# Output phase and GRU gate phase reworked: recurrent gate products start before the layer-1 sweep ends, the residual add moves to the tensor engine, and final row normalisation is shared by VectorE and ScalarE

A Trainium2 kernel in raw Bass, reviewed for correctness before it was run.

## The reference

~~~python
import numpy as np
import jax
import jax.numpy as jnp
def _softmax(x, axis=-1):
    return jax.nn.softmax(x, axis=axis)
def _gelu(x):
    return jax.nn.gelu(x, approximate=True)
def _silu(x):
    return jax.nn.silu(x)
def _sigmoid(x):
    return jax.nn.sigmoid(x)
def _layernorm(x, axis=-1, eps=1e-05):
    m = jnp.mean(x, axis=axis, keepdims=True)
    v = jnp.var(x, axis=axis, keepdims=True)
    return (x - m) / jnp.sqrt(v + eps)
def _scatter_add(tgt, idx, src, axis=0):
    return tgt.at[idx].add(src)
def _segment_sum(src, seg, n):
    return jax.ops.segment_sum(src, seg, n)
kernel_name = 'mk_gnn_resnorm_d2_gnn_r8_ef6e15'
def setup_inputs(seed: int=0):
    np.random.seed(seed)
    _w = jnp.asarray
    def _rec_inputs():
        import jax
        import jax.numpy as jnp
        _gk = jax.random.key(seed)
        x = -0.000202 + 1 * jax.random.normal(jax.random.fold_in(_gk, 1), (6250, 128), jnp.float32)
        _s = jax.random.randint(jax.random.fold_in(_gk, 2), (100000,), 0, 6250, jnp.int32)
        _d = jax.random.randint(jax.random.fold_in(_gk, 3), (100000,), 0, 6250, jnp.int32)
        _loop = jnp.arange(6250, dtype=jnp.int32)
        src = jnp.concatenate([_s, _d, _loop])
        dst = jnp.concatenate([_d, _s, _loop])
        _o = jnp.argsort(dst, stable=True)
        src = src[_o]
        dst = dst[_o]
        edge_type_8 = jax.random.randint(jax.random.fold_in(_gk, 13), (206250,), 0, 8, jnp.int32)
        edge_weight = jax.random.uniform(jax.random.fold_in(_gk, 14), (206250,), jnp.float32, 0.0, 0.999998)
        return (x, src, dst, edge_type_8, edge_weight)
    x, src, dst, edge_type_8, edge_weight = _rec_inputs()
    def _L0_gnn_setup():
        import jax, jax.numpy as jnp
        import numpy as np
        N_NODES = 6250
        N_EDGES = 100000
        IN_DIM = 128
        OUT_DIM = 128
        NUM_RELS = 8
        key = jax.random.key(seed)
        k_feat, k_rel, k_w, k_src, k_dst, k_rt = jax.random.split(key, 6)
        feat = jax.random.normal(k_feat, (N_NODES, IN_DIM), dtype=jnp.float32)
        limit = float(np.sqrt(6.0 / (IN_DIM + OUT_DIM)))
        rel_emb = jax.random.uniform(k_rel, (NUM_RELS, IN_DIM, OUT_DIM), dtype=jnp.float32, minval=-limit, maxval=limit)
        edge_weight = jax.random.uniform(k_w, (N_EDGES,), dtype=jnp.float32)
        src = jax.random.randint(k_src, (N_EDGES,), 0, N_NODES, dtype=jnp.int32)
        dst = jax.random.randint(k_dst, (N_EDGES,), 0, N_NODES, dtype=jnp.int32)
        rel_type = jax.random.randint(k_rt, (N_EDGES,), 0, NUM_RELS, dtype=jnp.int32)
        return {'feat': feat, 'rel_emb': rel_emb, 'edge_weight': edge_weight, 'src': src, 'dst': dst, 'rel_type': rel_type}
    _L0_gnn_all = _L0_gnn_setup()
    _L0_gnn_in = {k: v for k, v in _L0_gnn_all.items() if k in ('rel_emb',)}
    del _L0_gnn_all
    def _L1_gnn_setup():
        import jax, jax.numpy as jnp
        import numpy as np
        N_NODES = 6250
        N_EDGES = 100000
        DIM = 128
        BN_EPS = 1e-05
        key = jax.random.key(seed)
        ks = jax.random.split(key, 12)
        d = DIM
        s = 1.0 / np.sqrt(d)
        x = jax.random.normal(ks[0], (N_NODES, d), dtype=jnp.float32)
        edge_index = jax.random.randint(ks[1], (2, N_EDGES), 0, N_NODES, dtype=jnp.int64)
        W_msg = jax.random.uniform(ks[2], (d, d), jnp.float32, -s, s)
        b_msg = jax.random.uniform(ks[3], (d,), jnp.float32, -s, s)
        sa = 1.0 / np.sqrt(2 * d)
        W_att = jax.random.uniform(ks[4], (2 * d, 1), jnp.float32, -sa, sa)
        b_att = jax.random.uniform(ks[5], (1,), jnp.float32, -sa, sa)
        W_ih = jax.random.uniform(ks[6], (3 * d, d), jnp.float32, -s, s)
        b_ih = jax.random.uniform(ks[7], (3 * d,), jnp.float32, -s, s)
        W_hh = jax.random.uniform(ks[8], (3 * d, d), jnp.float32, -s, s)
        b_hh = jax.random.uniform(ks[9], (3 * d,), jnp.float32, -s, s)
        gamma = jnp.ones((d,), jnp.float32)
        beta = jnp.zeros((d,), jnp.float32)
        return {'x': x, 'edge_index': edge_index, 'W_msg': W_msg, 'b_msg': b_msg, 'W_att': W_att, 'b_att': b_att, 'W_ih': W_ih, 'b_ih': b_ih, 'W_hh': W_hh, 'b_hh': b_hh, 'gamma': gamma, 'beta': beta}
    _L1_gnn_all = _L1_gnn_setup()
    _L1_gnn_in = {k: v for k, v in _L1_gnn_all.items() if k in ('W_msg', 'b_msg', 'W_att', 'b_att', 'W_ih', 'b_ih', 'W_hh', 'b_hh', 'gamma', 'beta')}
    del _L1_gnn_all
    return {'x': x, 'src': src, 'dst': dst, 'edge_type_8': edge_type_8, 'edge_weight': edge_weight, 'L0_gnn_rel_emb': _L0_gnn_in['rel_emb'], 'L1_gnn_W_msg': _L1_gnn_in['W_msg'], 'L1_gnn_b_msg': _L1_gnn_in['b_msg'], 'L1_gnn_W_att': _L1_gnn_in['W_att'], 'L1_gnn_b_att': _L1_gnn_in['b_att'], 'L1_gnn_W_ih': _L1_gnn_in['W_ih'], 'L1_gnn_b_ih': _L1_gnn_in['b_ih'], 'L1_gnn_W_hh': _L1_gnn_in['W_hh'], 'L1_gnn_b_hh': _L1_gnn_in['b_hh'], 'L1_gnn_gamma': _L1_gnn_in['gamma'], 'L1_gnn_beta': _L1_gnn_in['beta']}
def reference(x, src, dst, edge_type_8, edge_weight, L0_gnn_rel_emb, L1_gnn_W_msg, L1_gnn_b_msg, L1_gnn_W_att, L1_gnn_b_att, L1_gnn_W_ih, L1_gnn_b_ih, L1_gnn_W_hh, L1_gnn_b_hh, L1_gnn_gamma, L1_gnn_beta):
    import jax
    import jax.numpy as jnp
    def _L0_gnn_ref(feat, rel_emb, edge_weight, src, dst, rel_type):
        import jax, jax.numpy as jnp
        import numpy as np
        N_NODES = 6250
        N_EDGES = 100000
        IN_DIM = 128
        OUT_DIM = 128
        NUM_RELS = 8
        src_feat = feat[src]
        num_rels = rel_emb.shape[0]
        msg = jnp.zeros((src_feat.shape[0], rel_emb.shape[2]), dtype=src_feat.dtype)
        for r in range(num_rels):
            mask = (rel_type == r)[:, None]
            msg = msg + jnp.where(mask, src_feat @ rel_emb[r], jnp.zeros((), dtype=src_feat.dtype))
        msg = msg * edge_weight[:, None]
        return jax.ops.segment_sum(msg, dst, num_segments=feat.shape[0])
    def _L1_gnn_ref(x, edge_index, W_msg, b_msg, W_att, b_att, W_ih, b_ih, W_hh, b_hh, gamma, beta):
        import jax, jax.numpy as jnp
        import numpy as np
        N_NODES = 6250
        N_EDGES = 100000
        DIM = 128
        BN_EPS = 1e-05
        num_nodes, d = x.shape
        src = edge_index[0]
        dst = edge_index[1]
        xs = x[src]
        xd = x[dst]
        att = jax.nn.sigmoid(xs @ W_att[:d] + xd @ W_att[d:] + b_att)
        messages = (xs @ W_msg + b_msg) * att
        aggregated = jax.ops.segment_sum(messages, dst, num_segments=num_nodes)
        gi = aggregated @ W_ih.T + b_ih
        gh = x @ W_hh.T + b_hh
        i_r, i_z, i_n = jnp.split(gi, 3, axis=1)
        h_r, h_z, h_n = jnp.split(gh, 3, axis=1)
        r = jax.nn.sigmoid(i_r + h_r)
        z = jax.nn.sigmoid(i_z + h_z)
        n = jnp.tanh(i_n + r * h_n)
        h_new = (1.0 - z) * n + z * x
        mean = jnp.mean(h_new, axis=0)
        var = jnp.var(h_new, axis=0)
        return gamma * (h_new - mean) * jax.lax.rsqrt(var + BN_EPS) + beta
    edge_index = jnp.stack([src, dst])
    x = _layernorm(x + _L0_gnn_ref(x, L0_gnn_rel_emb, edge_weight, src, dst, edge_type_8), axis=-1)
    x = _layernorm(x + _L1_gnn_ref(x, edge_index, L1_gnn_W_msg, L1_gnn_b_msg, L1_gnn_W_att, L1_gnn_b_att, L1_gnn_W_ih, L1_gnn_b_ih, L1_gnn_W_hh, L1_gnn_b_hh, L1_gnn_gamma, L1_gnn_beta), axis=-1)
    return x
_drawn_inputs = setup_inputs
def setup_inputs(seed=0):
    import zlib
    import numpy as np
    out = dict(_drawn_inputs(seed))
    spreads = {'L1_gnn_gamma': (1.0, 0.2), 'L1_gnn_beta': (0.0, 0.1)}
    factors = {'L1_gnn_b_ih': 4.217, 'L1_gnn_b_hh': 5.288}
    for name, (base, spread) in spreads.items():
        noise = np.random.default_rng([zlib.crc32(name.encode()), seed]).standard_normal(out[name].shape)
        drawn = base * np.exp(spread * noise) if base else spread * noise
        out[name] = jnp.asarray(drawn.astype(out[name].dtype))
    for name, factor in factors.items():
        out[name] = (out[name] * factor).astype(out[name].dtype)
    return out
~~~

## The kernel before

This version passed the check below.

Parts that the change does not touch are left out, as marked.

~~~python
import concourse.bass as bass
from concourse import mybir
from contextlib import ExitStack
F32 = mybir.dt.float32
I32 = mybir.dt.int32
F16 = mybir.dt.float16
U32 = mybir.dt.uint32
ALU = mybir.AluOpType
ACT = mybir.ActivationFunctionType
AX = mybir.AxisListType
P = 128
NODES = 6250
FEAT = 128
RELS = 8
EDGES = 206250
EPS = 1e-5
TILES = 13
GROUP = TILES * P
GROUPS = -(-EDGES // GROUP)
LAST_EDGES = EDGES - (GROUPS - 1) * GROUP
SLOTS = 4
ROUNDS = GROUPS // SLOTS
WINDOW = 58
WINDOWS = -(-NODES // WINDOW)
BLOCKS = -(-NODES // P)
LAST_ROWS = NODES - (BLOCKS - 1) * P
PADDED = BLOCKS * P
SUM_COLS = PADDED + WINDOW
CHUNK = 448
CHUNKS = PADDED // CHUNK
MSG_ROW = FEAT + 1
MSG_ALL = FEAT + 2
PANEL = 8
PANELS = -(-GROUPS // PANEL)
LAST_PANEL = GROUPS - (PANELS - 1) * PANEL
CHUNK_BLOCKS = 7
COUNT_CHUNKS = BLOCKS // CHUNK_BLOCKS
BANK_BLOCKS = 8
BANKS = -(-BLOCKS // BANK_BLOCKS)
BANK_COLS = BANK_BLOCKS * WINDOW
PANEL_COLS = PANEL * WINDOW
TILE_WINDOW = 16
KEYS = BLOCKS * TILE_WINDOW
TILE_START = [min(max(round(P * NODES / EDGES * t) - 5, 0), WINDOW - TILE_WINDOW) for t in range(TILES)]
HOT_SLOTS = 4
WORDS = 6
ROWS_WORD = 4
COUNT_COLS = BLOCKS * WINDOW
NO_MATCH = -1.0
REL_TURN = 8
REL_TURNS = (BLOCKS - 1) // REL_TURN
BASE_TURN = 1
WORDS_TURN = 2
WORD_STORES = 4
QUAD = 4
QUAD_COLS = QUAD * P
QUADS = -(-BLOCKS // QUAD)
OUT_BATCHES = ((0, 5), (5, 10), (10, QUADS))
assert TILE_START[-1] + TILE_WINDOW == WINDOW and PANELS % 2 == 0 and COUNT_CHUNKS * CHUNK_BLOCKS == BLOCKS
assert GROUPS % WORD_STORES == 0 and REL_TURNS * REL_TURN + 1 == BLOCKS and ROUNDS * SLOTS == GROUPS and (BLOCKS - 1) % 4 == 0 and CHUNKS * CHUNK == PADDED
def build(nc, x, src, dst, edge_type, edge_weight, rel_emb, w_msg, b_msg, w_att, b_att, w_ih, b_ih,
          w_hh, b_hh, gamma, beta, out):
    ctx = ExitStack()
    with ctx:
        def sb(name, shape, dt=F32):
            return ctx.enter_context(nc.sbuf_tensor(name, shape, dt))
        def sem(name):
            return ctx.enter_context(nc.semaphore(name))
        rel_table = nc.dram_tensor("rel_table", (NODES, RELS * FEAT), F32, kind="Internal").ap()
        rel_table_rows = rel_table.rearrange("n (r f) -> (n r) f", r=RELS)
        count_table = nc.dram_tensor("count_table", (GROUPS, P, COUNT_COLS), F16, kind="Internal").ap()
        edge_table = nc.dram_tensor("edge_table", (P, GROUPS * WORDS * TILES), I32, kind="Internal").ap()
        msg_table = nc.dram_tensor("msg_table", (NODES, MSG_ROW), F32, kind="Internal").ap()
        ident = sb("ident", [P, P])
        ones = sb("ones", [P, P])
        window_iota_i = sb("window_iota_i", [P, WINDOW], I32)
# ... lines 77 to 84 left out
        att_dst_rep = sb("att_dst_rep", [P, P])
        w_ih_t = sb("w_ih_t", [P, 3, P])
        w_hh_t = sb("w_hh_t", [P, 3, P])
        b_ih_c = sb("b_ih_c", [P, 3])
        b_hh_c = sb("b_hh_c", [P, 3])
        gate_bias = sb("gate_bias", [P, 2])
        gamma_c = sb("gamma_c", [P, 1])
        beta_c = sb("beta_c", [P, 1])
        node_space = sb("node_space", [P, PADDED + SUM_COLS])
        nodes_t = node_space[:, 0:PADDED]
        sums_t = node_space[:, PADDED:]
        att_rows = sb("att_rows", [P, SUM_COLS])
        row_space = sb("row_space", [P, BLOCKS * MSG_ALL])
        node_rows = row_space[:, 0:PADDED]
        msg_rows = row_space[:, :].rearrange("p (b m) -> p b m", b=BLOCKS)
        stage_space = sb("stage_space", [P, COUNT_CHUNKS * CHUNK_BLOCKS * PANEL_COLS // 2])
# ... lines 101 to 149 left out
        psum = ctx.enter_context(nc.psum_tensor("psum", [P, 8, 512], F32))
# ... lines 151 to 202 left out
        panel_added = sem("panel_added")
        sweep_done = [sem(f"sweep_done{layer}") for layer in range(2)]
        x_pads_clear = sem("x_pads_clear")
        x_rows_here = sem("x_rows_here")
        sums_turned = sem("sums_turned")
        rows_added = sem("rows_added")
        row_stats = sem("row_stats")
        norm_step = [sem(f"norm_step{n}") for n in range(1 + len(OUT_BATCHES))]
        std_ready = [sem(f"std_ready{n}") for n in range(1 + len(OUT_BATCHES))]
        x1_rows_ready = sem("x1_rows_ready")
        x1_turned = sem("x1_turned")
        x1_copied = sem("x1_copied")
        msg_mm = sem("msg_mm")
        msg_biased = sem("msg_biased")
        msg_stored = [sem(f"msg_stored{s}") for s in range(4)]
        att_mm = sem("att_mm")
        att_copied = sem("att_copied")
        att_end_clear = sem("att_end_clear")
        gates_mm = sem("gates_mm")
        rz_ready = sem("rz_ready")
        n_input = sem("n_input")
        n_step = sem("n_step")
        n_ready = sem("n_ready")
        h_step = sem("h_step")
        h_ready = sem("h_ready")
        h_stats = sem("h_stats")
        bn_step = sem("bn_step")
        bn_std = sem("bn_std")
        bn_ready = sem("bn_ready")
        y_scaled = sem("y_scaled")
        y_added = sem("y_added")
        y_turned = sem("y_turned")
        y_copied = sem("y_copied")
        y_stats = sem("y_stats")
        out_ready = sem("out_ready")
        out_stored = sem("out_stored")
        block = ctx.enter_context(nc.Block())
        def bank_width(c):
            return min(BANK_BLOCKS, BLOCKS - c * BANK_BLOCKS) * WINDOW
        def over_blocks(engine, body):
            with engine.Fori(0, (BLOCKS - 1) // 4) as r:
                for s in range(4):
                    body(r * 4 + s, r, s)
            body(BLOCKS - 1, (BLOCKS - 1) // 4, 0)
        def quad_blocks(q):
            return range(q * QUAD, min((q + 1) * QUAD, BLOCKS))
        def quad_cols(q):
            return slice(q * QUAD_COLS, min((q + 1) * QUAD_COLS, PADDED))
        def quad_width(q):
            return len(quad_blocks(q)) * P
        def quad_rows(array, q):
            rows = array[q * QUAD_COLS:min((q + 1) * QUAD_COLS, NODES), :]
            blocks = len(quad_blocks(q))
            return rows.rearrange("(b p) f -> p b f", b=blocks), P if blocks > 1 else LAST_ROWS
        def rel_turns(engine, body, first, end):
            with engine.Fori(first, end) as turn:
                for s in range(REL_TURN):
                    body(turn * REL_TURN + s, turn, s)
        def load_edges(engine, to, array, here):
            full = (GROUPS - 1) * GROUP
            engine.dma_start(to[0:GROUPS - 1, :],
                             array[0:full].rearrange("(g e) -> g e", e=GROUP)).then_inc(here, 16)
            engine.dma_start(to[GROUPS - 1:GROUPS, 0:LAST_EDGES],
                             array[full:EDGES].rearrange("(g e) -> g e", g=1)).then_inc(here, 16)
        def msg_block(i):
            return row_space[:, columns(i, MSG_ALL)]
        def columns(i, width):
            return slice(i * width, (i + 1) * width) if isinstance(i, int) else bass.ds(i * width, width)
        def by_case(engine, windows_fit, every):
            case_value = engine.value_load(case_i[0:1, 0:1], min_val=0, max_val=1)
            with engine.If(case_value < 1):
                windows_fit()
            with engine.Else():
                every()
        def over_panels(engine, body):
# ... lines 278 to 282 left out
        WORD_COLS = WORDS * TILES
        def load_words(sp, g, s, here):
            sp.dma_start(words[:, s, :, :].rearrange("p w t -> p (w t)"),
                         edge_table[:, columns(g, WORD_COLS)]).then_inc(here, 16)
        @block.sync
        def _(sp):
            def load_x(turn, half):
                first = turn * REL_TURN + half * 4
                sp.wait_ge(x_turned, first + 4)
                sp.dma_start(x_slots[:, half * 4:half * 4 + 4, :],
                             x[bass.ds(first * P, 4 * P), :].rearrange("(b p) f -> p b f", b=4))\
# ... lines 294 to 309 left out
            for s in range(REL_TURN):
                if s == 4:
                    sp.wait_ge(x_turned, BLOCKS - 4)
                    sp.dma_start(x_slots[0:LAST_ROWS, 0, :], x[(BLOCKS - 1) * P:NODES, :])\
                      .then_inc(x_here[0], 16)
                store_rows((REL_TURNS - 1) * REL_TURN + s, REL_TURNS - 1, s)
            store_rows(BLOCKS - 1, REL_TURNS, 0)
            sp.wait_ge(words_stored, 16 * WORD_STORES)
            def words_layer0():
                with sp.Fori(0, ROUNDS) as r:
                    for s in range(SLOTS):
                        g = r * SLOTS + s
                        sp.wait_ge(one_window.added, g + 1)
                        load_words(sp, g, s, one_window.words_here[s])
            def words_all(layer):
                sems = all_windows[layer]
                def run():
                    with sp.Fori(0, GROUPS) as g:
                        sp.wait_ge(sems.added, g * WINDOWS + 1)
                        load_words(sp, g, 0, sems.words_here[0])
                return run
            by_case(sp, words_layer0, words_all(0))
            def counts_layer1():
                for s in range(2):
                    sp.wait_ge(counts_stored[s], 16 * (2 * ROUNDS + 1))
                def load_counts(k, turn, parity, groups):
                    for c in range(COUNT_CHUNKS):
                        sp.wait_ge(factors_ready, k * BLOCKS + (c + 1) * CHUNK_BLOCKS)
                        cols = slice(c * CHUNK_BLOCKS * WINDOW, (c + 1) * CHUNK_BLOCKS * WINDOW)
                        counts_from = count_table[bass.ds(k * PANEL, groups), :, cols]
                        sp.dma_start(counts[:, c, 0:groups, :], counts_from.rearrange("g p n -> p g n"))\
                          .then_inc(counts_here[c], 16)
                over_panels(sp, load_counts)
            def tables_layer1():
                sp.wait_ge(msg_biased, QUADS + 2)
                def store_messages(i, r, s):
                    rows = LAST_ROWS if isinstance(i, int) and i == BLOCKS - 1 else P
                    sp.dma_start(msg_table[bass.ds(i * P, rows), :], msg_block(i)[0:rows, 0:MSG_ROW])\
                      .then_inc(msg_stored[s], 16)
                over_blocks(sp, store_messages)
                words_all(1)()
            by_case(sp, counts_layer1, tables_layer1)
            for q in range(QUADS):
                sp.wait_ge(out_ready, q + 1)
                to, partitions = quad_rows(out, q)
                sp.dma_start(to, node_rows[0:partitions, quad_cols(q)].rearrange("p (b f) -> p b f", f=FEAT))\
                  .then_inc(out_stored, 16)
            sp.wait_ge(out_stored, 16 * QUADS)
        @block.gpsimd
        def _(pool):
            pool.memset(ident[:, :], 0.0).then_inc(ident_made, 1)
            pool.memset(ones[:, :], 1.0).then_inc(consts_made, 1)
            pool.memset(eps[:, :], EPS).then_inc(consts_made, 1)
            pool.wait_ge(ident_made, 1)
            pool.affine_select(out=ident[:, :], in_=ident[:, :], compare_op=ALU.not_equal, fill=1.0,
                               base=0, pattern=[[-1, P]], channel_multiplier=1).then_inc(ident_made, 1)
            for t in range(TILES):
                last = pool.memset(tile_starts[:, t:t + 1], float(TILE_START[t]))
            last.then_inc(starts_made, 1)
            pool.memset(base_row[:, :], 0).then_inc(base_clear, 1)
            pool.wait_ge(pads_set, 5)
            load_edges(pool, raw_src.bitcast(I32), src, raw_here)
# ... lines 372 to 382 left out
            pool.dma_start(w_hh_rows[:, :, :], w_hh.rearrange("(g p) f -> p g f", p=P)).then_inc(weights_here, 16)
            pool.dma_start(b_ih_c[:, :], b_ih.rearrange("(g p) -> p g", p=P), allow_slow_non_contiguous=True).then_inc(weights_here, 16)
            pool.dma_start(b_hh_c[:, :], b_hh.rearrange("(g p) -> p g", p=P), allow_slow_non_contiguous=True).then_inc(weights_here, 16)
            pool.dma_start(gamma_c[:, :], gamma.rearrange("(p a) -> p a", a=1)).then_inc(weights_here, 16)
            pool.dma_start(beta_c[:, :], beta.rearrange("(p a) -> p a", a=1)).then_inc(weights_here, 16)
# ... lines 388 to 401 left out
            pool.wait_ge(words_stored, 16 * WORD_STORES)
            pool.memset(sums_t[:, :], 0.0).then_inc(sums_clear, 1)
            def gather_group(table, width, plane, s, rows_here):
                pool.sem_inc(gathers_begun, 1)
# ... lines 406 to 423 left out
            for s in range(4):
                pool.wait_ge(rel_stored[s], 16 * ((BLOCKS - 1) // 4 + (2 if s == 0 else 1)))
            pool.wait_ge(base_ready, 1)
            pool.wait_ge(consts_cast, 3)
            by_case(pool, gather_layer0, gather_all(0, rel_table_rows, FEAT))
            pool.wait_ge(rows_added, QUADS + 4)
            pool.memset(sums_t[:, :], 0.0).then_inc(sums_clear, 1)
            def q_windows():
                def fill(k, turn, parity, groups):
# ... lines 433 to 442 left out
            def gather_messages():
                for s in range(4):
                    pool.wait_ge(msg_stored[s], 16 * ((BLOCKS - 1) // 4 + (2 if s == 0 else 1)))
                gather_all(1, msg_table, MSG_ROW)()
            by_case(pool, q_windows, gather_messages)
        @block.scalar
        def _(act):
# ... lines 450 to 505 left out
            act.dma_start(x_rows[:, 0:last_quad].rearrange("p (b f) -> p b f", f=FEAT),
                          x[0:last_quad, :].rearrange("(b p) f -> p b f", p=P)).then_inc(x_rows_here, 16)
            act.dma_start(x_rows[0:LAST_ROWS, last_quad:PADDED], x[last_quad:NODES, :]).then_inc(x_rows_here, 16)
            by_case(act, counts_layer0, nothing)
            act.drain().then_inc(sweep_done[0], 1)
            act.wait_ge(norm_step[0], 5)
            nc.scalar.activation(norm[:, 5, :], norm[:, 4, :], ACT.Sqrt, bias=eps[:, 0:1])\
              .then_inc(std_ready[0], 1)
# ... lines 514 to 517 left out
            for q in range(QUADS):
                act.wait_ge(x1_turned, q + 1)
                nc.scalar.activation(nodes_t[:, quad_cols(q)], psum[:, q % 2, 0:quad_width(q)], ACT.Copy)\
                  .then_inc(x1_copied, 1)
                if q >= 2:
# ... lines 523 to 537 left out
            def sigmoids_all():
                sems = all_windows[1]
                with act.Fori(0, GROUPS) as g:
                    with act.Fori(0, WINDOWS) as w:
                        act.wait_ge(sems.rows_here[0], (g + 1) * (16 * TILES))
                        act.wait_ge(sems.added, g * WINDOWS + w + 1)
                        for t in range(TILES):
                            last = nc.scalar.activation(
                                select[:, 0, t, :], att_rows[:, bass.ds(w * WINDOW, WINDOW)],
                                ACT.Sigmoid, bias=gathered[:, 0, t, FEAT:MSG_ROW])
                        last.then_inc(sems.sigmoids_ready, 1)
            by_case(act, sigmoids_layer1, sigmoids_all)
            def gates(j, half):
                act.wait_ge(gates_mm, j + 1)
                for gate in range(2):
                    nc.scalar.activation(gru[:, half, gate, :], psum[:, 4 * half + gate, 0:CHUNK],
                                         ACT.Sigmoid, bias=gate_bias[:, gate:gate + 1]).then_inc(rz_ready, 1)
                act.wait_ge(n_input, j + 1)
                nc.scalar.activation(gru[:, half, 3, :], gru[:, half, 2, :], ACT.Tanh, bias=b_ih_c[:, 2:3])\
                  .then_inc(n_ready, 1)
            with act.Fori(0, CHUNKS // 2) as r:
                for half in range(2):
                    gates(r * 2 + half, half)
            act.wait_ge(bn_step, 1)
            nc.scalar.activation(bn[:, 2:3], bn[:, 1:2], ACT.Sqrt, bias=eps[:, 0:1]).then_inc(bn_std, 1)
            act.wait_ge(bn_ready, 1)
            def scale_h(q):
                nc.scalar.activation(sums_t[:, quad_cols(q)], sums_t[:, quad_cols(q)], ACT.Identity,
                                     bias=bn[:, 6:7], scale=bn[:, 4:5]).then_inc(y_scaled, 1)
            def out_rows(n):
                first, end = OUT_BATCHES[n]
                blocks = slice(first * QUAD, min(end * QUAD, BLOCKS))
                act.wait_ge(norm_step[n + 1], 5)
                nc.scalar.activation(norm[:, 5, blocks], norm[:, 4, blocks], ACT.Sqrt, bias=eps[:, 0:1])\
                  .then_inc(std_ready[n + 1], 1)
                act.wait_ge(norm_step[n + 1], 7)
                for q in range(first, end):
                    for i in quad_blocks(q):
                        last = nc.scalar.activation(node_rows[:, columns(i, P)], node_rows[:, columns(i, P)],
                                                    ACT.Identity, bias=norm[:, 1, i:i + 1],
                                                    scale=norm[:, 6, i:i + 1])
                    last.then_inc(out_ready, 1)
            scale_h(0)
            scale_h(1)
            for q in range(QUADS):
                if q + 2 < QUADS:
                    scale_h(q + 2)
                act.wait_ge(y_turned, q + 1)
                nc.scalar.activation(node_rows[:, quad_cols(q)], psum[:, q % 4, 0:quad_width(q)], ACT.Copy)\
                  .then_inc(y_copied, 1)
                for n, (first, end) in enumerate(OUT_BATCHES):
                    if q == min(end + 1, QUADS - 1):
                        out_rows(n)
        @block.tensor
        def _(pe):
            pe.sem_inc(rel_mm, 2)
            pe.sem_inc(x_turned, REL_TURN)
            pe.sem_inc(one_window.summed, 2)
            pe.sem_inc(hot_used, HOT_SLOTS)
            pe.sem_inc(factors_used, CHUNK_BLOCKS)
            def turn_x(i, turn, s):
                pe.wait_ge(x_here[s // 4], (turn + 1) * 16)
                pe.wait_ge(xt_copied, i + 1)
                nc.tensor.transpose(psum[:, 2 + s % 2, 0:P], x_slots[:, s, :], ident[:, :])\
                  .then_inc(x_turned, 1)
            def multiply_x(i, turn, s):
                pe.wait_ge(xt_copied, i + 3)
                pe.wait_ge(rel_copied, i + 1)
                for half in range(2):
                    last = nc.tensor.matmul(psum[:, 4 + 2 * (s % 2) + half, :], xt_slots[:, s % 2, :],
                                            rel_w[:, 4 * half:4 * half + 4, :].rearrange("p r o -> p (r o)"),
                                            start=True, stop=True)
                last.then_inc(rel_mm, 1)
            def both(i, turn, s):
# ... lines 612 to 654 left out
            def products_layer0():
                sems = one_window
                with pe.Fori(0, ROUNDS) as r:
                    for s in range(SLOTS):
# ... lines 659 to 664 left out
                        for t in range(TILES):
                            pe.wait_ge(hot_ready, g * TILES + t + 1)
                            count_tile(t, (s * TILES + t) % HOT_SLOTS)
            def count_tile(t, slot):
                for c in range(BANKS):
                    blocks = min(BANK_BLOCKS, BLOCKS - c * BANK_BLOCKS)
# ... lines 671 to 687 left out
            def sum_all(layer):
                sems = all_windows[layer]
                def run():
                    with pe.Fori(0, GROUPS) as g:
                        with pe.Fori(0, WINDOWS) as w:
                            pe.wait_ge(sems.rows_here[0], (g + 1) * (16 * TILES))
                            pe.wait_ge(sems.select_ready, g * WINDOWS + w + 1)
                            sum_group(0, 0, 0, sems)
                return run
            by_case(pe, products_layer0, sum_all(0))
            def turn_quad(q, bank, blocks_from):
                for n, i in enumerate(quad_blocks(q)):
                    last = nc.tensor.transpose(psum[:, bank, n * P:(n + 1) * P],
                                               blocks_from[:, columns(i, P)], ident[:, :])
                return last
            pe.wait_ge(sweep_done[0], 2)
            for q in range(QUADS):
                pe.wait_ge(rows_added, q + 1)
                turn_quad(q, q % 4, sums_t).then_inc(sums_turned, 1)
            def multiply_x1(q):
                pe.wait_ge(x1_copied, q + 3)
                pe.wait_ge(msg_biased, q + 1)
                for n, i in enumerate(quad_blocks(q)):
                    last = nc.tensor.matmul(
                        psum[:, 2 + 2 * (q % 2) + n // 2, n % 2 * MSG_ALL:(n % 2 + 1) * MSG_ALL],
                        nodes_t[:, columns(i, P)], table_w[:, :], start=True, stop=True)
                last.then_inc(msg_mm, 1)
                pe.wait_ge(att_copied, q + 1)
                nc.tensor.matmul(psum[:, 6 + q % 2, 0:quad_width(q)], att_dst_rep[:, :],
                                 nodes_t[:, quad_cols(q)], start=True, stop=True).then_inc(att_mm, 1)
            pe.wait_ge(rep_ready, 1)
            for q in range(QUADS):
                pe.wait_ge(x1_rows_ready, q + 1)
                pe.wait_ge(x1_copied, q + 1)
                turn_quad(q, q % 2, node_rows).then_inc(x1_turned, 1)
                if q >= 1:
                    multiply_x1(q - 1)
            multiply_x1(QUADS - 1)
            by_case(pe, products_layer1, sum_all(1))
            pe.wait_ge(sweep_done[1], 1)
            def gate_products(j, half):
                pe.wait_ge(h_ready, j + 1)
                cols = bass.ds(j * CHUNK, CHUNK)
                for gate in range(2):
                    nc.tensor.matmul(psum[:, 4 * half + gate, 0:CHUNK], w_ih_t[:, gate, :], sums_t[:, cols],
                                     start=True, stop=False)
                    nc.tensor.matmul(psum[:, 4 * half + gate, 0:CHUNK], w_hh_t[:, gate, :], nodes_t[:, cols],
                                     start=False, stop=True)
                nc.tensor.matmul(psum[:, 4 * half + 2, 0:CHUNK], w_ih_t[:, 2, :], sums_t[:, cols],
                                 start=True, stop=True)
                nc.tensor.matmul(psum[:, 4 * half + 3, 0:CHUNK], w_hh_t[:, 2, :], nodes_t[:, cols],
                                 start=True, stop=True).then_inc(gates_mm, 1)
            with pe.Fori(0, CHUNKS // 2) as r:
                for half in range(2):
                    gate_products(r * 2 + half, half)
            for q in range(QUADS):
                pe.wait_ge(y_added, q + 1)
                pe.wait_ge(y_copied, q + 1)
                turn_quad(q, q % 4, sums_t).then_inc(y_turned, 1)
        @block.vector
        def _(dve):
            v = nc.vector
            dve.sem_inc(rows_added, 4)
            dve.sem_inc(msg_biased, 2)
            dve.sem_inc(att_copied, 2)
            dve.sem_inc(h_ready, 2)
            dve.sem_inc(y_copied, 4)
            dve.sem_inc(one_window.select_ready, 2)
            dve.sem_inc(one_window.added, SLOTS)
            dve.sem_inc(factors_ready, BLOCKS)
            dve.sem_inc(panel_added, 1)
            for layer in range(2):
                dve.sem_inc(all_windows[layer].added, 1)
            tail = slice(LAST_EDGES, GROUP)
            v.memset(x_rows[:, (QUADS - 1) * QUAD_COLS:PADDED], 0.0).then_inc(x_pads_clear, 1)
            v.memset(table_bias[:, MSG_ROW:MSG_ALL], 0.0).then_inc(bias_clear, 1)
            v.memset(raw_dst_big.bitcast(I32)[96:P, tail], 1 << 20).then_inc(pads_set, 1)
# ... lines 765 to 770 left out
            def step(*instructions):
                for instruction in instructions:
                    instruction.then_inc(prep_step, 1)
                steps[0] += len(instructions)
                dve.wait_ge(prep_step, steps[0])
            def tiles(raw):
# ... lines 777 to 790 left out
            dve.wait_ge(ident_made, 2)
            v.tensor_scalar(diag[g, 0, :], ident[g, g], group_lo, None, ALU.mult).then_inc(diag_ready, 1)
            v.tensor_scalar(diag[g, 1, :], ident[g, g], miss[g, TILES:TILES + 1], None, ALU.mult)\
             .then_inc(diag_ready, 1)
# ... lines 795 to 842 left out
            def add_window(entry, columns_from, added, done):
                base = dve.value_load(base_row[0:1, bass.ds(entry, 1)], min_val=0, max_val=NODES - 1)
                dve.wait_ge(added, done)
                to = sums_t[:, bass.ds(base, WINDOW)]
                v.tensor_add(to, to, columns_from).then_inc(added, 1)
            def layer0():
                sems = one_window
# ... lines 850 to 873 left out
            def layer1():
                v.memset(psum[:, 1, 0:PANEL_COLS], 0.0).then_inc(sums_clear, 1)
                dve.wait_ge(sums_clear, 3)
                def scale(k, turn, parity, groups):
                    for b in range(BLOCKS):
# ... lines 879 to 884 left out
                        dve.wait_ge(sigmoids_ready, (k + 2) * BLOCKS + b + 1)
                        v.tensor_mul(factor, factor, counts[:, c, 0:groups, cols]).then_inc(factors_ready, 1)
                        if b in range(3, 3 + 2 * PANEL, 2):
                            add_before(k, (b - 3) // 2, 1 - parity)
# ... lines 889 to 896 left out
            def sweep_all(layer):
                sems = all_windows[layer]
                def run():
                    with dve.Fori(0, GROUPS) as g:
                        with dve.Fori(0, WINDOWS) as w:
# ... lines 902 to 914 left out
                            to = sums_t[:, bass.ds(w * WINDOW, WINDOW)]
                            v.tensor_add(to, to, psum[:, 0, 0:WINDOW]).then_inc(sems.added, 1)
                return run
            dve.wait_ge(consts_cast, 3)
            dve.wait_ge(sums_clear, 1)
            by_case(dve, layer0, sweep_all(0))
            dve.drain().then_inc(sweep_done[0], 1)
            def quad_stats(q, done):
                for i in quad_blocks(q):
                    last = v.bn_stats(stats[:, i, :], node_rows[:, columns(i, P)])
# ... lines 925 to 934 left out
            quad_stats(QUADS - 1, row_stats)
            def normalisers(n, first, end, quads_done):
                sems = norm_step[n]
                b = slice(first * QUAD, min(end * QUAD, BLOCKS))
                dve.wait_ge(quads_done, end)
                v.tensor_add(norm[:, 1, b], stats[:, b, 1], stats[:, b, 4]).then_inc(sems, 1)
                v.tensor_sub(norm[:, 2, b], stats[:, b, 1], stats[:, b, 4]).then_inc(sems, 1)
                v.tensor_add(norm[:, 3, b], stats[:, b, 2], stats[:, b, 5]).then_inc(sems, 1)
                dve.wait_ge(sems, 3)
                v.tensor_scalar(norm[:, 0, b], norm[:, 1, b], 0.5, None, ALU.mult)
# ... lines 945 to 947 left out
                dve.wait_ge(sems, 4)
                v.tensor_add(norm[:, 4, b], norm[:, 7, b], norm[:, 3, b]).then_inc(sems, 1)
                dve.wait_ge(std_ready[n], 1)
                v.reciprocal(norm[:, 6, b], norm[:, 5, b]).then_inc(sems, 1)
                dve.wait_ge(sems, 6)
                v.scalar_tensor_tensor(norm[:, 1, b], norm[:, 0, b], -1.0, norm[:, 6, b], ALU.mult, ALU.mult)\
                 .then_inc(sems, 1)
            normalisers(0, 0, QUADS, row_stats)
            def x1_rows(q):
                for i in quad_blocks(q):
                    last = v.tensor_scalar(node_rows[:, columns(i, P)], node_rows[:, columns(i, P)],
                                           norm[:, 0, i:i + 1], norm[:, 6, i:i + 1],
                                           ALU.subtract, ALU.mult)
                last.then_inc(x1_rows_ready, 1)
            def bias_messages(q):
                dve.wait_ge(msg_mm, q + 1)
                blocks = quad_blocks(q)
                for n in range(0, len(blocks), 2):
                    pair = min(2, len(blocks) - n)
                    cols = slice(blocks[n] * MSG_ALL, (blocks[n] + pair) * MSG_ALL)
                    last = v.tensor_add(
                        row_space[:, cols].rearrange("p (b m) -> p b m", b=pair),
                        psum[:, 2 + 2 * (q % 2) + n // 2, 0:pair * MSG_ALL].rearrange("p (b m) -> p b m", b=pair),
                        table_bias[:, :].rearrange("p (b m) -> p b m", b=1).broadcast_to((P, pair, MSG_ALL)))
                last.then_inc(msg_biased, 1)
            for q in range(QUADS):
                x1_rows(q)
                if q >= 3:
                    bias_messages(q - 3)
            for q in range(QUADS - 3, QUADS):
                bias_messages(q)
            v.memset(att_rows[:, PADDED:SUM_COLS], 0.0).then_inc(att_end_clear, 1)
            dve.wait_ge(sums_clear, 2)
            by_case(dve, layer1, sweep_all(1))
            dve.drain().then_inc(sweep_done[1], 1)
            def update(j, half, valid):
                cols = bass.ds(j * CHUNK, CHUNK)
                slot = gru[:, half, :, :]
                dve.wait_ge(rz_ready, j * 2 + 2)
                v.scalar_tensor_tensor(slot[:, 4, :], psum[:, 4 * half + 3, 0:CHUNK], b_hh_c[:, 2:3],
                                       slot[:, 0, :], ALU.add, ALU.mult).then_inc(n_step, 1)
                dve.wait_ge(n_step, j + 1)
                v.tensor_add(slot[:, 2, :], slot[:, 4, :], psum[:, 4 * half + 2, 0:CHUNK]).then_inc(n_input, 1)
                dve.wait_ge(n_ready, j + 1)
                v.tensor_sub(slot[:, 5, :], nodes_t[:, cols], slot[:, 3, :]).then_inc(h_step, 1)
                dve.wait_ge(h_step, j * 2 + 1)
                v.tensor_mul(slot[:, 5, :], slot[:, 5, :], slot[:, 1, :]).then_inc(h_step, 1)
                dve.wait_ge(h_step, j * 2 + 2)
                v.tensor_add(sums_t[:, cols], slot[:, 5, :], slot[:, 3, :]).then_inc(h_ready, 1)
                dve.wait_ge(h_ready, j + 3)
                v.bn_stats(bn_stats[:, columns(j, 1), :].rearrange("p i s -> p (i s)"),
                           sums_t[:, bass.ds(j * CHUNK, valid)]).then_inc(h_stats, 1)
            with dve.Fori(0, CHUNKS // 2 - 1) as r:
                for half in range(2):
                    update(r * 2 + half, half, CHUNK)
            update(CHUNKS - 2, 0, CHUNK)
            update(CHUNKS - 1, 1, NODES - (CHUNKS - 1) * CHUNK)
            dve.wait_ge(h_stats, CHUNKS)
            v.bn_aggr(bn[:, 0:2], bn_stats[:, :, :].rearrange("p j s -> p (j s)")).then_inc(bn_step, 1)
            dve.wait_ge(bn_std, 1)
            v.reciprocal(bn[:, 3:4], bn[:, 2:3]).then_inc(bn_step, 1)
            dve.wait_ge(bn_step, 2)
            v.tensor_mul(bn[:, 4:5], bn[:, 3:4], gamma_c[:, :]).then_inc(bn_step, 1)
            dve.wait_ge(bn_step, 3)
            v.tensor_mul(bn[:, 5:6], bn[:, 0:1], bn[:, 4:5]).then_inc(bn_step, 1)
            dve.wait_ge(bn_step, 4)
            v.tensor_sub(bn[:, 6:7], beta_c[:, :], bn[:, 5:6]).then_inc(bn_ready, 1)
            def rows_stats(q):
                dve.wait_ge(y_copied, q + 5)
                quad_stats(q, y_stats)
                for n, (first, end) in enumerate(OUT_BATCHES):
                    if q == end - 1:
                        normalisers(n + 1, first, end, y_stats)
            for q in range(QUADS):
                dve.wait_ge(y_scaled, q + 1)
                v.tensor_add(sums_t[:, quad_cols(q)], sums_t[:, quad_cols(q)], nodes_t[:, quad_cols(q)])\
                 .then_inc(y_added, 1)
                if q >= 2:
                    rows_stats(q - 2)
            rows_stats(QUADS - 2)
            rows_stats(QUADS - 1)
INPUTS = ["x", "src", "dst", "edge_type_8", "edge_weight", "L0_gnn_rel_emb", "L1_gnn_W_msg",
          "L1_gnn_b_msg", "L1_gnn_W_att", "L1_gnn_b_att", "L1_gnn_W_ih", "L1_gnn_b_ih",
          "L1_gnn_W_hh", "L1_gnn_b_hh", "L1_gnn_gamma", "L1_gnn_beta"]
def kernel(**inputs):
    import numpy as np
    import concourse.bacc as bacc
    from concourse import mybir as mb
    from concourse.bass_utils import run_bass_kernel_spmd
    nc = bacc.Bacc("TRN2", target_bir_lowering=False, num_devices=1)
    arrays, args = {}, []
    for name in INPUTS:
        a = np.ascontiguousarray(inputs[name])
        arrays[f"in_{name}"] = a
        args.append(nc.dram_tensor(f"in_{name}", a.shape, mb.dt.from_np(a.dtype), kind="ExternalInput").ap())
    out = nc.dram_tensor("out", (NODES, FEAT), F32, kind="ExternalOutput").ap()
    build(nc, *args, out)
    result = run_bass_kernel_spmd(nc, [arrays], core_ids=[0])
    return result.results[0]["out"]
~~~

## The change

The change shortens the tail of the kernel. The first chunk's `w_hh` products need only `nodes_t`, so the tensor engine issues them into the upper PSUM banks before it waits for the layer-1 sweep. The residual add becomes a second accumulating identity matmul, which turns the block at the same time. The final normalisation runs in four batches, with VectorE taking the even blocks of each quad and ScalarE the odd ones, and each engine reporting to the store queue on its own semaphore.

~~~diff
--- before.py
+++ after.py
@@ -54,9 +54,9 @@
 WORD_STORES = 4
 QUAD = 4
 QUAD_COLS = QUAD * P
 QUADS = -(-BLOCKS // QUAD)
-OUT_BATCHES = ((0, 5), (5, 10), (10, QUADS))
+OUT_BATCHES = ((0, 4), (4, 8), (8, 11), (11, QUADS))
 assert TILE_START[-1] + TILE_WINDOW == WINDOW and PANELS % 2 == 0 and COUNT_CHUNKS * CHUNK_BLOCKS == BLOCKS
 assert GROUPS % WORD_STORES == 0 and REL_TURNS * REL_TURN + 1 == BLOCKS and ROUNDS * SLOTS == GROUPS and (BLOCKS - 1) % 4 == 0 and CHUNKS * CHUNK == PADDED
 def build(nc, x, src, dst, edge_type, edge_weight, rel_emb, w_msg, b_msg, w_att, b_att, w_ih, b_ih,
           w_hh, b_hh, gamma, beta, out):
@@ -229,13 +229,13 @@
         bn_step = sem("bn_step")
         bn_std = sem("bn_std")
         bn_ready = sem("bn_ready")
         y_scaled = sem("y_scaled")
-        y_added = sem("y_added")
         y_turned = sem("y_turned")
         y_copied = sem("y_copied")
         y_stats = sem("y_stats")
-        out_ready = sem("out_ready")
+        out_dve = sem("out_dve")
+        out_act = sem("out_act")
         out_stored = sem("out_stored")
         block = ctx.enter_context(nc.Block())
         def bank_width(c):
             return min(BANK_BLOCKS, BLOCKS - c * BANK_BLOCKS) * WINDOW
@@ -349,9 +349,10 @@
                 over_blocks(sp, store_messages)
                 words_all(1)()
             by_case(sp, counts_layer1, tables_layer1)
             for q in range(QUADS):
-                sp.wait_ge(out_ready, q + 1)
+                sp.wait_ge(out_dve, q + 1)
+                sp.wait_ge(out_act, q + 1)
                 to, partitions = quad_rows(out, q)
                 sp.dma_start(to, node_rows[0:partitions, quad_cols(q)].rearrange("p (b f) -> p b f", f=FEAT))\
                   .then_inc(out_stored, 16)
             sp.wait_ge(out_stored, 16 * QUADS)
@@ -555,10 +556,10 @@
                 act.wait_ge(n_input, j + 1)
                 nc.scalar.activation(gru[:, half, 3, :], gru[:, half, 2, :], ACT.Tanh, bias=b_ih_c[:, 2:3])\
                   .then_inc(n_ready, 1)
             with act.Fori(0, CHUNKS // 2) as r:
-                for half in range(2):
-                    gates(r * 2 + half, half)
+                for half in (1, 0):
+                    gates(r * 2 + 1 - half, half)
             act.wait_ge(bn_step, 1)
             nc.scalar.activation(bn[:, 2:3], bn[:, 1:2], ACT.Sqrt, bias=eps[:, 0:1]).then_inc(bn_std, 1)
             act.wait_ge(bn_ready, 1)
             def scale_h(q):
@@ -571,13 +572,16 @@
                 nc.scalar.activation(norm[:, 5, blocks], norm[:, 4, blocks], ACT.Sqrt, bias=eps[:, 0:1])\
                   .then_inc(std_ready[n + 1], 1)
                 act.wait_ge(norm_step[n + 1], 7)
                 for q in range(first, end):
-                    for i in quad_blocks(q):
+                    for i in quad_blocks(q)[1::2]:
                         last = nc.scalar.activation(node_rows[:, columns(i, P)], node_rows[:, columns(i, P)],
                                                     ACT.Identity, bias=norm[:, 1, i:i + 1],
                                                     scale=norm[:, 6, i:i + 1])
-                    last.then_inc(out_ready, 1)
+                    if len(quad_blocks(q)) > 1:
+                        last.then_inc(out_act, 1)
+                    else:
+                        act.sem_inc(out_act, 1)
             scale_h(0)
             scale_h(1)
             for q in range(QUADS):
                 if q + 2 < QUADS:
@@ -723,28 +727,34 @@
                 if q >= 1:
                     multiply_x1(q - 1)
             multiply_x1(QUADS - 1)
             by_case(pe, products_layer1, sum_all(1))
-            pe.wait_ge(sweep_done[1], 1)
-            def gate_products(j, half):
+            def gate_products(j, half, first):
                 pe.wait_ge(h_ready, j + 1)
                 cols = bass.ds(j * CHUNK, CHUNK)
+                for gate in range(3):
+                    nc.tensor.matmul(psum[:, 4 * half + gate, 0:CHUNK], w_hh_t[:, gate, :], nodes_t[:, cols],
+                                     start=True, stop=(gate == 2))
+                if first:
+                    pe.wait_ge(sweep_done[1], 1)
                 for gate in range(2):
                     nc.tensor.matmul(psum[:, 4 * half + gate, 0:CHUNK], w_ih_t[:, gate, :], sums_t[:, cols],
-                                     start=True, stop=False)
-                    nc.tensor.matmul(psum[:, 4 * half + gate, 0:CHUNK], w_hh_t[:, gate, :], nodes_t[:, cols],
                                      start=False, stop=True)
-                nc.tensor.matmul(psum[:, 4 * half + 2, 0:CHUNK], w_ih_t[:, 2, :], sums_t[:, cols],
-                                 start=True, stop=True)
-                nc.tensor.matmul(psum[:, 4 * half + 3, 0:CHUNK], w_hh_t[:, 2, :], nodes_t[:, cols],
+                nc.tensor.matmul(psum[:, 4 * half + 3, 0:CHUNK], w_ih_t[:, 2, :], sums_t[:, cols],
                                  start=True, stop=True).then_inc(gates_mm, 1)
-            with pe.Fori(0, CHUNKS // 2) as r:
-                for half in range(2):
-                    gate_products(r * 2 + half, half)
+            gate_products(0, 1, True)
+            gate_products(1, 0, False)
+            with pe.Fori(1, CHUNKS // 2) as r:
+                for half in (1, 0):
+                    gate_products(r * 2 + 1 - half, half, False)
             for q in range(QUADS):
-                pe.wait_ge(y_added, q + 1)
+                pe.wait_ge(y_scaled, q + 1)
                 pe.wait_ge(y_copied, q + 1)
-                turn_quad(q, q % 4, sums_t).then_inc(y_turned, 1)
+                for n, i in enumerate(quad_blocks(q)):
+                    to = psum[:, q % 4, n * P:(n + 1) * P]
+                    nc.tensor.matmul(to, nodes_t[:, columns(i, P)], ident[:, :], start=True, stop=False)
+                    last = nc.tensor.matmul(to, sums_t[:, columns(i, P)], ident[:, :], start=False, stop=True)
+                last.then_inc(y_turned, 1)
         @block.vector
         def _(dve):
             v = nc.vector
             dve.sem_inc(rows_added, 4)
@@ -983,12 +993,12 @@
             def update(j, half, valid):
                 cols = bass.ds(j * CHUNK, CHUNK)
                 slot = gru[:, half, :, :]
                 dve.wait_ge(rz_ready, j * 2 + 2)
-                v.scalar_tensor_tensor(slot[:, 4, :], psum[:, 4 * half + 3, 0:CHUNK], b_hh_c[:, 2:3],
+                v.scalar_tensor_tensor(slot[:, 4, :], psum[:, 4 * half + 2, 0:CHUNK], b_hh_c[:, 2:3],
                                        slot[:, 0, :], ALU.add, ALU.mult).then_inc(n_step, 1)
                 dve.wait_ge(n_step, j + 1)
-                v.tensor_add(slot[:, 2, :], slot[:, 4, :], psum[:, 4 * half + 2, 0:CHUNK]).then_inc(n_input, 1)
+                v.tensor_add(slot[:, 2, :], slot[:, 4, :], psum[:, 4 * half + 3, 0:CHUNK]).then_inc(n_input, 1)
                 dve.wait_ge(n_ready, j + 1)
                 v.tensor_sub(slot[:, 5, :], nodes_t[:, cols], slot[:, 3, :]).then_inc(h_step, 1)
                 dve.wait_ge(h_step, j * 2 + 1)
                 v.tensor_mul(slot[:, 5, :], slot[:, 5, :], slot[:, 1, :]).then_inc(h_step, 1)
@@ -997,12 +1007,12 @@
                 dve.wait_ge(h_ready, j + 3)
                 v.bn_stats(bn_stats[:, columns(j, 1), :].rearrange("p i s -> p (i s)"),
                            sums_t[:, bass.ds(j * CHUNK, valid)]).then_inc(h_stats, 1)
             with dve.Fori(0, CHUNKS // 2 - 1) as r:
-                for half in range(2):
-                    update(r * 2 + half, half, CHUNK)
-            update(CHUNKS - 2, 0, CHUNK)
-            update(CHUNKS - 1, 1, NODES - (CHUNKS - 1) * CHUNK)
+                for half in (1, 0):
+                    update(r * 2 + 1 - half, half, CHUNK)
+            update(CHUNKS - 2, 1, CHUNK)
+            update(CHUNKS - 1, 0, NODES - (CHUNKS - 1) * CHUNK)
             dve.wait_ge(h_stats, CHUNKS)
             v.bn_aggr(bn[:, 0:2], bn_stats[:, :, :].rearrange("p j s -> p (j s)")).then_inc(bn_step, 1)
             dve.wait_ge(bn_std, 1)
             v.reciprocal(bn[:, 3:4], bn[:, 2:3]).then_inc(bn_step, 1)
@@ -1011,22 +1021,20 @@
             dve.wait_ge(bn_step, 3)
             v.tensor_mul(bn[:, 5:6], bn[:, 0:1], bn[:, 4:5]).then_inc(bn_step, 1)
             dve.wait_ge(bn_step, 4)
             v.tensor_sub(bn[:, 6:7], beta_c[:, :], bn[:, 5:6]).then_inc(bn_ready, 1)
-            def rows_stats(q):
-                dve.wait_ge(y_copied, q + 5)
-                quad_stats(q, y_stats)
-                for n, (first, end) in enumerate(OUT_BATCHES):
-                    if q == end - 1:
-                        normalisers(n + 1, first, end, y_stats)
-            for q in range(QUADS):
-                dve.wait_ge(y_scaled, q + 1)
-                v.tensor_add(sums_t[:, quad_cols(q)], sums_t[:, quad_cols(q)], nodes_t[:, quad_cols(q)])\
-                 .then_inc(y_added, 1)
-                if q >= 2:
-                    rows_stats(q - 2)
-            rows_stats(QUADS - 2)
-            rows_stats(QUADS - 1)
+            for n, (first, end) in enumerate(OUT_BATCHES):
+                for q in range(first, end):
+                    dve.wait_ge(y_copied, q + 5)
+                    quad_stats(q, y_stats)
+                normalisers(n + 1, first, end, y_stats)
+                dve.wait_ge(norm_step[n + 1], 7)
+                for q in range(first, end):
+                    for i in quad_blocks(q)[::2]:
+                        last = v.tensor_scalar(node_rows[:, columns(i, P)], node_rows[:, columns(i, P)],
+                                               norm[:, 0, i:i + 1], norm[:, 6, i:i + 1],
+                                               ALU.subtract, ALU.mult)
+                    last.then_inc(out_dve, 1)
 INPUTS = ["x", "src", "dst", "edge_type_8", "edge_weight", "L0_gnn_rel_emb", "L1_gnn_W_msg",
           "L1_gnn_b_msg", "L1_gnn_W_att", "L1_gnn_b_att", "L1_gnn_W_ih", "L1_gnn_b_ih",
           "L1_gnn_W_hh", "L1_gnn_b_hh", "L1_gnn_gamma", "L1_gnn_beta"]
 def kernel(**inputs):
~~~

## The check

The check is the build for the chip, then a run in the instruction-level simulator with its race detector on. The run must end, and the outputs must be finite and agree with the reference within bounds. The ways it can end:

A. it passes
B. a data race: two accesses to the same memory (SBUF, PSUM or DRAM) that nothing orders, a PSUM bank conflict among them
C. a semaphore race: a wait that different increments can meet, or an increment or clear that is not ordered with a wait and can change what the wait sees
D. deadlock or hang: instructions wait on each other for ever, whether the build finds the cycle, the simulator stops, or the run times out
E. NaN or inf turns up in an output or on the way
F. wrong values: finite, but they differ from the reference by more than the check allows
G. a read of memory that was never written or still holds another tile's data, or an access out of bounds
H. the build refuses the kernel: no space, an operand or instruction that the hardware rules do not allow, or a check of the builder such as low-precision accumulation
I. the chip stops the program with an error

## The review, before the run

Sizes: BLOCKS = 49, QUADS = 13 (quad 12 has one block), CHUNKS = 14. The batches cover quads 0-3, 4-7, 8-10 and 11-12.

**Early gate products.** `gate_products(0, 1, True)` writes banks 4, 5 and 6 before `pe.wait_ge(sweep_done[1], 1)`. The visible sweep code uses banks 0 and 1.
- The last earlier readers of banks 4 to 6 are `bias_messages` on VectorE and the attention copies on ScalarE.
- Both precede, in program order, the sigmoids and factors that the layer-1 products consume. That part of the products is not shown, but the data dependence requires it.
- `nodes_t` is complete: `multiply_x1(12)` waits `x1_copied` for 15.
- `sums_t`, and banks 0 to 3 for chunk 1, are touched only after the sweep wait. Safe.

**Half order.** PE, ScalarE and VectorE all give even chunks half 1 and odd chunks half 0. The last two updates are (12, 1) and (13, 0). `h_ready` starts at 2, so chunk j waits for update j-2, which used the same banks. Safe.

**Accumulation groups.** Gates 0 and 1 stay open in separate banks. `h_n` is now in bank 4·half+2 and `i_n` in 4·half+3, and both VectorE reads were swapped to match. Safe.

**Residual on PE.** Each block runs a start matmul and then a stop matmul before the next block's start. A later start in the bank clears written-bits but not finished data. `nodes_t.T @ I + sums_t.T @ I` is the intended sum, and the pad columns are finite. `y_scaled` orders the read of `sums_t`; `y_copied` (4 in advance) orders reuse of banks 0 to 3. Safe.

**Batches and deadlock.** ScalarE calls `out_rows` at q = 5, 9, 12 and 12. The copies each batch needs are already done by then. `norm_step` reaches 5 before the square root and 7 before use, and `std_ready` grows with the batch list. No cycle.

**In-place rows.** VectorE takes `[::2]` and ScalarE `[1::2]`, so the blocks are disjoint. Both start after `norm_step` 7, hence after the statistics have read the rows. Safe.

**Store counts.** `out_dve` gets 13 increments, each on a VectorE instruction. `out_act` also gets 13, but not all of one kind. Quads 0 to 11 use `last.then_inc(out_act, 1)`, which fires when the activation completes. Quad 12 has no odd block, so it uses `act.sem_inc(out_act, 1)`.

This is the place that deserves the least trust. A bare semaphore increment runs on the sequencer. The Trainium skill's PSUM page says that such an instruction waits only for earlier engine instructions to be dispatched, not completed. Elsewhere this kernel uses `act.drain().then_inc(sweep_done[0], 1)` for that purpose.

In batch (11, 13), ScalarE dispatches blocks 45 and 47 and then reaches the bare increment, with no wait between.
- Before quad 11 completes, `out_act` is 11. Either the activation or the `sem_inc` can make it 12.
- SP's `sp.wait_ge(out_act, q + 1)` for q = 11 waits for 12, so either increment can meet it.
- `out_dve` does not close the gap. It covers only blocks 44 and 46, and VectorE may finish first.
- If `sem_inc` wins, the store of quad 11 reads blocks 45 and 47 while ScalarE is still writing them.

Earlier quads are protected, because the waits on `norm_step[4]` follow from a square root completing after batch 2. The `sem_inc` calls at engine start are safe because they precede every engine increment they share a count with.

The detector should name the ambiguous wait. It might instead report the overlapping read and write, or pass if it treats `sem_inc` as ordered behind the activation.

Chances: A 0.26, B 0.14, C 0.50, D 0.02, E 0.01, F 0.03, G 0.01, H 0.02, I 0.01.

Forecast: C

## The result

The version failed with a semaphore race.

~~~text
SemaphoreRace: SP (I-565) waits for semaphore $225 out_act >= 12, which can be met by Activation (I-2657) (incremented it to 12) and also by Activation (I-2658) (incremented it to 13): on hardware the wait may pass after either.
~~~

## The repair

A later version passed the same check. Against the failing version:

~~~diff
--- before.py
+++ after.py
@@ -345,19 +345,19 @@
                 def store_messages(i, r, s):
                     rows = LAST_ROWS if isinstance(i, int) and i == BLOCKS - 1 else P
                     sp.dma_start(msg_table[bass.ds(i * P, rows), :], msg_block(i)[0:rows, 0:MSG_ROW])\
                       .then_inc(msg_stored[s], 16)
                 over_blocks(sp, store_messages)
                 words_all(1)()
             by_case(sp, counts_layer1, tables_layer1)
             for q in range(QUADS):
                 sp.wait_ge(out_dve, q + 1)
-                sp.wait_ge(out_act, q + 1)
+                sp.wait_ge(out_act, min(q + 1, QUADS - 1))
                 to, partitions = quad_rows(out, q)
                 sp.dma_start(to, node_rows[0:partitions, quad_cols(q)].rearrange("p (b f) -> p b f", f=FEAT))\
                   .then_inc(out_stored, 16)
             sp.wait_ge(out_stored, 16 * QUADS)
         @block.gpsimd
         def _(pool):
             pool.memset(ident[:, :], 0.0).then_inc(ident_made, 1)
             pool.memset(ones[:, :], 1.0).then_inc(consts_made, 1)
             pool.memset(eps[:, :], EPS).then_inc(consts_made, 1)
@@ -573,20 +573,18 @@
                   .then_inc(std_ready[n + 1], 1)
                 act.wait_ge(norm_step[n + 1], 7)
                 for q in range(first, end):
                     for i in quad_blocks(q)[1::2]:
                         last = nc.scalar.activation(node_rows[:, columns(i, P)], node_rows[:, columns(i, P)],
                                                     ACT.Identity, bias=norm[:, 1, i:i + 1],
                                                     scale=norm[:, 6, i:i + 1])
                     if len(quad_blocks(q)) > 1:
                         last.then_inc(out_act, 1)
-                    else:
-                        act.sem_inc(out_act, 1)
             scale_h(0)
             scale_h(1)
             for q in range(QUADS):
                 if q + 2 < QUADS:
                     scale_h(q + 2)
                 act.wait_ge(y_turned, q + 1)
                 nc.scalar.activation(node_rows[:, quad_cols(q)], psum[:, q % 4, 0:quad_width(q)], ACT.Copy)\
                   .then_inc(y_copied, 1)
                 for n, (first, end) in enumerate(OUT_BATCHES):
~~~

## Which parts matter

Each of these was run through the same check:

- only the part of the repair at lines 354 to 354 (from `sp.wait_ge(out_act, q + 1)`) of the failing version: failed with a semaphore race, as before
- only the part of the repair at lines 582 to 583 (from `else:`) of the failing version: deadlocked ("DeadlockException: Deadlock detected! / simulate(): machine quiescent with 5 timeline(s) still parked — deadlock: /   core 0 I-568: parked on SemWait { wait: SyncWait { sync_type: semaphore, id: 225, ant_name: Some("out_act"), wait_mode: sem_ge_imm, wait_value: Some(13), wait_reg: None }, receive_overhead_ns: 0 }")

## Why

The fault is the second kind of increment on `out_act`. In `out_rows`, quads that have odd blocks report with `last.then_inc(out_act, 1)`, which is attached to an activation. Quad 12 has only block 48, so `quad_blocks(q)[1::2]` is empty and the new branch runs `act.sem_inc(out_act, 1)` instead. That increment belongs to no activation.

The count runs as follows. Quads 0 to 11 give twelve activation increments, and quad 12 gives the thirteenth as a bare one. In the last batch, `(11, QUADS)`, ScalarE issues the activations for blocks 45 and 47. The second of them carries the increment to 12. ScalarE then reaches `act.sem_inc(out_act, 1)` with nothing between them that waits for that activation to complete.

SP's store loop waits `sp.wait_ge(out_act, q + 1)`, which is `>= 12` at q = 11. This matches the message. I-2657 incremented the semaphore to 12 and its neighbour I-2658 to 13 in the simulated run, but the order of the two is not enforced. If the bare increment lands first, the count goes from 11 to 12 and the wait passes while block 47's activation, and possibly block 45's, is still in flight. The store of quad 11 then reads columns of `node_rows` that are still being written. `out_dve >= 12` does not help, because it covers only VectorE's blocks 44 and 46.

The repair has two parts, and both are needed.

- Deleting the `else:` branch removes the ambiguous increment. Every remaining increment of `out_act` is attached to an activation, so 12 can only mean that quad 11's activations have completed. With this part alone the run deadlocked. In code order, SP's store loop reaches q = 12 and waits at I-568 for `out_act` 13. ScalarE's last increment is quad 11's, which makes 12, and no later line raises it. This is a missing increment, not a cycle.
- `min(q + 1, QUADS - 1)` lowers the q = 12 wait to 12, which the earlier activations meet. With this part alone the run failed with a semaphore race as before, because the bare increment could still meet the wait for 12.

This is a cure, not a way to silence the check. The store of quad 12 reads only block 48, which VectorE normalises in place and reports through `out_dve` 13. ScalarE's earlier copy of that quad into `node_rows` is ordered before VectorE by `y_copied`. So no ScalarE work needs a thirteenth count.

The repair leaves the rest of the change as it was: the early gate products, the swapped halves and banks, the residual matmul and the batch list. The repaired version passed with all of these in place, so none of them caused a failure under this check.

No run showed a store reading unfinished rows. By code order I-2657 is block 47's activation, so in the simulated run the activation's increment came first; what the tool reports is that nothing enforces that order. A drain carrying the thirteenth increment, as in `act.drain().then_inc(sweep_done[0], 1)`, would be another candidate: not run.

## On a chip

Harm is possible. The Trainium skill's PSUM page says that a sequencer-only instruction waits for earlier instructions to be dispatched, not completed, so the count could reach 12 early and the DMA could store blocks 45 and 47 before ScalarE has finished them. This rests on that page and on the tool's words "on hardware the wait may pass after either"; nothing was run on a chip.

## The review in hindsight

The review named the fault and chose the right letter. The deciding step was to ask what kind each `out_act` increment is, and not only how many there are: "`out_act` also gets 13, but not all of one kind." It then worked out that the count stands at 11 before quad 11 completes, that either the activation or the bare increment can make it 12, and that the q = 11 wait asks for exactly 12. The message shows that same wait and two neighbouring ScalarE instructions.

It also checked the two things that could have closed the gap. `out_dve` covers other blocks, and no wait stands between quad 11's activations and the bare increment. Its reason why earlier quads are safe, the `norm_step[4]` waits, agrees with a tool message that names only the wait for 12.

It left open whether the detector would report overlapping accesses instead, and the run answered that. No real flaw shows in the steps that led to the forecast.

## What to carry to other kernels

When work is split between engines and one share is empty for the last trip, look at what stands in for the missing completion increment. A bare `sem_inc` after an engine instruction does not mean that instruction has completed, so where it shares a count with completion increments, check that something orders it against each of them that a waiter may still be counting. Where no work exists and the waiter needs nothing else from that engine, one cure is to drop the increment and lower the wait together: here either half alone failed, one with the same race and one with a deadlock.
